# A change to a kernel

A Trainium2 kernel in Tile for eight cores. Each change is traced through the code before it is run; then its result is given, and at the end why.

## The inputs

From the reference program:

~~~python
kernel_name = 'mk_xattn_ffn_d1_seqx_r8_f20e63'
~~~

The reference program's inputs, by name, type and shape, before any split over the cores:

~~~text
x: bfloat16 [16, 128, 256]
fside_S2_0: bfloat16 [128]
ctx_2048: bfloat16 [16, 128, 256]
L0_xattn_k: bfloat16 [16, 256]
L0_ffn_w_gate: bfloat16 [256, 8]
L0_ffn_w1: bfloat16 [8, 256, 512]
L0_ffn_w3: bfloat16 [8, 256, 512]
L0_ffn_w2: bfloat16 [8, 512, 256]
~~~

## The kernel

This version passes the check below.

~~~python
import numpy as np
import ml_dtypes
from concourse import mybir
import concourse.bass as bass
from concourse.libnrt import PhysicalAddress, logical_to_physical_core_id
from concourse.kernels.custom_comms.operand import get_peer_info
F32 = mybir.dt.float32
BF = mybir.dt.bfloat16
ALU = mybir.AluOpType
AF = mybir.ActivationFunctionType
CORES = ("core_a", "core_b", "hbm")
EPS = 1e-5
C = 64
def input_shard_spec():
    return {
        "x": (None, CORES, None),
        "ctx_2048": (None, CORES, None),
        "fside_S2_0": (CORES,),
        "L0_xattn_k": (CORES, None),
    }
def phys_of(arm, q):
    lg = arm.logical - arm.logical % 8 + q
    return PhysicalAddress.from_phys(logical_to_physical_core_id(lg, arm.node_id_4), node_id=arm.node_id_4)
def const_table():
    t = np.zeros((128, 128 * 4 + 64 + 8), np.float32)
    p = np.arange(128)[:, None]
    m = np.arange(128)[None, :]
    t[:, 0:128] = p == m
    t[:, 128:256] = p + m == 127
    t[:, 256:384] = (p % 16) == (m % 16)
    t[:, 384:512] = p <= m
    t[:, 512:576] = np.arange(1, 65)[None, :]
    t[:, 576:584] = -2e-7 * np.arange(8)[None, :]
    return t.astype(ml_dtypes.bfloat16)
def kernel(tc, ins, outs):
    nc = tc.nc
    x, ctx, kk, bias = ins["x"], ins["ctx_2048"], ins["L0_xattn_k"], ins["fside_S2_0"]
    wg, w1, w3, w2 = ins["L0_ffn_w_gate"], ins["L0_ffn_w1"], ins["L0_ffn_w3"], ins["L0_ffn_w2"]
    out = outs[0]
    V = nc.vector
    ctab = nc.inline_tensor(const_table())
    zero = nc.inline_tensor(np.zeros((2, 128), ml_dtypes.bfloat16))
    with (
        tc.sbuf_pool(name="const", bufs=1) as cp,
        tc.sbuf_pool(name="work", bufs=2) as wp,
        tc.tile_pool(name="dr", bufs=1, space=bass.MemoryType.DRAM) as dp,
        tc.psum_pool(name="pbig", bufs=4) as pbig,
        tc.psum_pool(name="pt", bufs=2) as pt,
        tc.psum_pool(name="pacc", bufs=1) as pacc,
    ):
        pad = dp.tile([2, 384], BF, name="pad")
        ct = cp.tile([128, 584], BF, name="ct")
        sk = cp.tile([128, 2], BF, name="sk")
        wgs = cp.tile([128, 2, 8], BF, name="wgs")
        xs = [cp.tile([128, 256], BF, name="xs%d" % h) for h in range(2)]
        cs = [cp.tile([128, 256], BF, name="cs%d" % h) for h in range(2)]
        def rows(t, h):
            return t[:, h * 8:(h + 1) * 8, :].rearrange("b i l -> i b l")
        nc.scalar.dma_start(out=pad[:, 128:384], in_=kk[:, :])
        nc.sync.dma_start(out=xs[0][:], in_=rows(x, 0))
        nc.gpsimd.dma_start(out=pad[:, 0:128], in_=zero[:, :])
        nc.sync.dma_start(out=xs[1][:], in_=rows(x, 1))
        nc.gpsimd.dma_start(out=ct[:, 0:256], in_=ctab[:, 0:256])
        nc.sync.dma_start(out=cs[0][:], in_=rows(ctx, 0))
        nc.sync.dma_start(out=cs[1][:], in_=rows(ctx, 1))
        nc.gpsimd.dma_start(out=wgs[:], in_=wg[:, :].rearrange("(k p) e -> p k e", p=128))
        nc.gpsimd.dma_start(out=ct[:, 256:584], in_=ctab[:, 256:584])
        for h in range(2):
            nc.gpsimd.dma_start(out=sk[:, h:h + 1], in_=bias[h * 8:h * 8 + 8].unsqueeze(1).unsqueeze(2).to_broadcast([8, 16, 1]))
        warm = cp.tile([128, 512], BF, name="warm")
        V.memset(warm[:].bitcast(mybir.dt.uint32), 0)
        epsb = cp.tile([128, 1], F32, name="epsb")
        V.memset(epsb[:], EPS)
        ones = cp.tile([128, 128], BF, name="ones")
        V.memset(ones[:], 1.0 / 256)
        rcv = [cp.tile([128, 8, 256], BF, name="rcv%d" % h) for h in range(2)]
        V.memset(rcv[0][:].bitcast(mybir.dt.uint32), 0)
        V.memset(rcv[1][:, 0:4, :].bitcast(mybir.dt.uint32), 0)
        nc.gpsimd.memset(rcv[1][:, 4:8, :].bitcast(mybir.dt.uint32), 0)
        with tc.collective(replica_groups=[list(range(8))], shared_outs=[rcv[0][:], rcv[1][:]], sems=2) as cc, tc.manual_schedule():
            body(tc, nc, cp, wp, dp, pbig, pt, pacc, rcv, cc, ctab, pad, ct, sk, wgs, xs, cs, warm, epsb, ones,
                 w1, w3, w2, out)
def body(tc, nc, cp, wp, dp, pbig, pt, pacc, rcv, cc, ctab, pad, ct, sk, wgs, xs, cs, warm, epsb, ones, w1, w3, w2, out):
    V, S, T, G, D = nc.vector, nc.scalar, nc.tensor, nc.gpsimd, nc.sync
    gt = [cp.tile([128, 256], BF, name="gt%d" % h) for h in range(2)]
    gn = [cp.tile([128, 256], BF, name="gn%d" % h) for h in range(2)]
    w1s = [cp.tile([128, 2, 2, 512], BF, name="w1s%d" % q) for q in range(4)]
    w3s = [cp.tile([128, 2, 2, 512], BF, name="w3s%d" % q) for q in range(4)]
    w2s = [cp.tile([128, 2, 4, 256], BF, name="w2s%d" % q) for q in range(4)]
    def load_w(q):
        D.dma_start(out=w1s[q][:], in_=w1[2 * q:2 * q + 2].rearrange("e (k p) i -> p e k i", p=128))
        D.dma_start(out=w3s[q][:], in_=w3[2 * q:2 * q + 2].rearrange("e (k p) i -> p e k i", p=128))
        D.dma_start(out=w2s[q][:], in_=w2[2 * q:2 * q + 2].rearrange("e (k p) i -> p e k i", p=128))
    for h in range(2):
        p0 = pad[:]
        D.dma_start(out=gt[h][:], in_=bass.AP(p0.tensor, p0.offset + h * 384 + 1, [[1, 128], [1, 256]]))
    for q in range(4):
        load_w(q)
    S.preload_act_table_set("natural_log_exp_and_others")
    ident = ct[:, 0:128]
    flipm = ct[:, 128:256]
    bmask = ct[:, 256:384]
    tri = ct[:, 384:512]
    iota1 = ct[:, 512:576]
    tie = ct[:, 576:584]
    skf = cp.tile([128, 2], F32, name="skf")
    mh = [cp.tile([128, 128], BF, name="mh%d" % h) for h in range(2)]
    acc = [pacc.tile([128, 512], F32, name="acc%d" % h) for h in range(2)]
    res = [cp.tile([128, 256], F32, name="res%d" % h) for h in range(2)]
    xn = [cp.tile([128, 256], BF, name="xn%d" % h) for h in range(2)]
    P = [[cp.tile([128, 2, C], BF, name="P%d%d" % (h, q)) for q in range(4)] for h in range(2)]
    PTs = [cp.tile([128, 4, 128], BF, name="PTs%d" % h) for h in range(2)]
    wgh = cp.tile([128, 2, 2, 8], BF, name="wgh")
    z = [dict(), dict()]
    def warmup(n, w=512):
        wt = pbig.tile([128, 512], F32, name="wt", tag="big")
        for i in range(n):
            T.matmul(wt[:, 0:w], warm[:, 0:128], warm[:, 0:w], start=True, stop=True)
    def ln_stats(h):
        st = wp.tile([128, 6], F32, name="st")
        mv = wp.tile([128, 2], F32, name="mv")
        rs = wp.tile([128, 1], F32, name="rs")
        V.bn_stats(st[:], xs[h][:])
        V.bn_aggr(mv[:], st[:])
        S.activation(rs[:], mv[:, 1:2], AF.Ln, bias=epsb[:])
        S.activation(rs[:], rs[:], AF.Exp, scale=-0.5)
        z[h].update(mv=mv, rs=rs)
    def ln_apply(h):
        v = cp.tile([128, 256], BF, name="v%d" % h)
        V.tensor_scalar(out=v[:], in0=xs[h][:], scalar1=z[h]["mv"][:, 0:1], scalar2=z[h]["rs"][:, 0:1], op0=ALU.subtract, op1=ALU.mult)
        z[h]["v"] = v
    def trans(h, src, name, evac):
        tp = pt.tile([128, 2, 128], BF, name="tp", tag="t")
        for s in range(2):
            T.transpose(tp[:, s, :], src[:, s * 128:(s + 1) * 128], ident)
        o = cp.tile([128, 2, 128], BF, name="%s%d" % (name, h))
        evac(o[:], tp[:])
        z[h][name] = o
    def toeplitz(h, evac):
        gp = pt.tile([128, 256], F32, name="gp", tag="t")
        T.matmul(gp[:], flipm, gt[h][:], start=True, stop=True)
        evac(gn[h][:], gp[:])
    def gate_prep():
        gm = acc[1][:, 256:264]
        for s in range(2):
            T.matmul(gm, ones[:], wgs[:, s, :], start=s == 0, stop=s == 1)
        wf = wp.tile([128, 2, 8], F32, name="wf")
        V.tensor_tensor(out=wf[:], in0=wgs[:], in1=gm.unsqueeze(1).to_broadcast([128, 2, 8]), op=ALU.subtract)
        V.tensor_scalar(out=wf[:], in0=wf[:], scalar1=1.0 / 30.0, scalar2=None, op0=ALU.mult)
        G.tensor_copy(wgh[:, 0], wf[:])
        G.tensor_tensor(out=wgh[:, 1], in0=wf[:], in1=wgh[:, 0], op=ALU.subtract)
    def kvm(h, s, E=V):
        kv = cp.tile([128, 8, 8, 16], BF, name="kv%d%d" % (h, s))
        E.tensor_tensor(
            out=kv[:],
            in0=z[h]["vT"][:, s, :].rearrange("p (i b) -> p i b", i=8).unsqueeze(2).to_broadcast([128, 8, 8, 16]),
            in1=z[h]["cT"][:, s, :].rearrange("p (j b) -> p j b", j=8).unsqueeze(1).to_broadcast([128, 8, 8, 16]),
            op=ALU.mult)
        z[h]["kv%d" % s] = kv
    def vxm(h):
        vx = wp.tile([128, 256], BF, name="vx")
        G.tensor_tensor(out=vx[:], in0=z[h]["v"][:], in1=cs[h][:], op=ALU.mult)
        z[h]["vx"] = vx
    def upm(h):
        up = pt.tile([128, 256], F32, name="up", tag="t")
        T.matmul(up[:], mh[h][:], z[h]["vx"][:], start=True, stop=True)
        z[h]["up"] = up
    def pum(h):
        pu = wp.tile([128, 256], BF, name="pu")
        V.tensor_tensor(out=pu[:], in0=z[h]["up"][:], in1=cs[h][:], op=ALU.mult)
        z[h]["pu"] = pu
    def resid(h):
        T.matmul(acc[h][:, 0:256], ident, xs[h][:], start=True, stop=False)
    def skipsum(h):
        T.matmul(acc[h][:, 0:256], ident, z[h]["pu"][:], start=False, stop=True)
    def conv(h, s, c):
        y = pbig.tile([128, 4, 8, 16], F32, name="y", tag="big")
        def sl(t):
            return z[h]["kv%d" % t][:, 4 * c:4 * c + 4].rearrange("p i j b -> p (i j b)")
        yo = y[:].rearrange("p i j b -> p (i j b)")
        if s == 0:
            T.matmul(yo, gn[h][:, 0:128], sl(0), start=True, stop=True)
        else:
            T.matmul(yo, gn[h][:, 128:256], sl(0), start=True, stop=False)
            T.matmul(yo, gn[h][:, 0:128], sl(1), start=False, stop=True)
        z[h]["y%d%d" % (s, c)] = y
    def ycopy(h, s, c):
        yb = wp.tile([128, 4, 8, 16], BF, name="yb", bufs=4)
        S.copy(yb[:], z[h]["y%d%d" % (s, c)][:])
        z[h]["y%d%d" % (s, c)] = yb
    def prod(h, s, c):
        src = z[h]["y%d%d" % (s, c)]
        pr = wp.tile([128, 4, 8, 16], BF, name="pr", bufs=4)
        V.tensor_tensor(
            out=pr[:], in0=src[:],
            in1=z[h]["cT"][:, s, c * 64:(c + 1) * 64].rearrange("p (i b) -> p i b", i=4).unsqueeze(2).to_broadcast([128, 4, 8, 16]),
            op=ALU.mult)
        z[h]["pr%d%d" % (s, c)] = pr
    def isum(h, s, c):
        pr = z[h]["pr%d%d" % (s, c)]
        for i in range(4):
            T.matmul(acc[h][:, s * 128:(s + 1) * 128], pr[:, i].rearrange("p j b -> p (j b)"), ident, start=False, stop=False)
    def r_sb(h):
        sb = wp.tile([128, 256], BF, name="sb")
        S.copy(sb[:], acc[h][:, 0:256])
        z[h]["sb"] = sb
    def r_res(h):
        S.copy(res[h][:], acc[h][:, 0:256])
    def r_stats(h):
        sb = z[h]["sb"]
        st = wp.tile([128, 6], F32, name="st2")
        mv = wp.tile([128, 2], F32, name="mv2")
        V.bn_stats(st[:], sb[:])
        z[h].update(mv2=mv, st2=st)
    def r_aggr(h):
        V.bn_aggr(z[h]["mv2"][:], z[h]["st2"][:])
    def r_trans(h, evac=S.copy):
        trans(h, z[h]["sb"], "sT", evac)
    def r_logits(h):
        lg = acc[h][:, 256:264]
        for s in range(2):
            for u in range(2):
                T.matmul(lg, z[h]["sT"][:, s, :], wgh[:, u, s, :], start=s == 0 and u == 0, stop=s == 1 and u == 1)
        z[h]["lg"] = lg
    def r_pick(h, fill=()):
        fill = list(fill)
        def gap():
            if fill:
                fill.pop(0)()
        mv, lg = z[h]["mv2"], z[h]["lg"]
        I32 = mybir.dt.int32
        ve, nv, y0, a1, y1, a2, y2 = [wp.tile([128, 1], F32, name="nw%d" % i) for i in range(7)]
        nr, m8 = [wp.tile([128, 8], F32, name="rt%d" % i) for i in range(2)]
        mask = wp.tile([128, 8], BF, name="mask")
        V.tensor_scalar(out=ve[:], in0=mv[:, 1:2], scalar1=EPS, scalar2=None, op0=ALU.add)
        V.tensor_scalar(out=nv[:], in0=mv[:, 1:2], scalar1=EPS, scalar2=-0.5, op0=ALU.add, op1=ALU.mult)
        V.tensor_scalar(out=y0[:].bitcast(I32), in0=ve[:].bitcast(I32), scalar1=-0.5, scalar2=float(0x5F3759DF), op0=ALU.mult, op1=ALU.add)
        V.scalar_tensor_tensor(out=a1[:], in0=y0[:], scalar=nv[:, 0:1], in1=y0[:], op0=ALU.mult, op1=ALU.mult)
        V.scalar_tensor_tensor(out=nr[:], in0=lg, scalar=y0[:, 0:1], in1=tie, op0=ALU.mult, op1=ALU.add)
        V.scalar_tensor_tensor(out=y1[:], in0=a1[:], scalar=1.5008909, in1=y0[:], op0=ALU.add, op1=ALU.mult)
        gap()
        V.max(m8[:], nr[:])
        V.scalar_tensor_tensor(out=a2[:], in0=y1[:], scalar=nv[:, 0:1], in1=y1[:], op0=ALU.mult, op1=ALU.mult)
        V.tensor_scalar(out=mask[:], in0=nr[:], scalar1=m8[:, 1:2], scalar2=None, op0=ALU.is_ge)
        gap()
        V.scalar_tensor_tensor(out=y2[:], in0=a2[:], scalar=1.5000006, in1=y1[:], op0=ALU.add, op1=ALU.mult)
        gap()
        z[h].update(mask=mask, rs2=y2)
    def r_xn(h):
        V.tensor_scalar(out=xn[h][:], in0=z[h]["sb"][:], scalar1=z[h]["mv2"][:, 0:1], scalar2=z[h]["rs2"][:, 0:1], op0=ALU.subtract, op1=ALU.mult)
    def r_cum(h):
        cum = acc[h][:, 264:272]
        T.matmul(cum, tri, z[h]["mask"][:], start=True, stop=True)
        z[h]["cum"] = cum
    def r_key(h):
        key = wp.tile([128, 8], BF, name="key")
        V.tensor_tensor(out=key[:], in0=z[h]["cum"], in1=z[h]["mask"][:], op=ALU.mult)
        z[h]["key"] = key
    def r_tanh(h):
        t = wp.tile([128, 8], F32, name="rt2")
        S.activation(t[:], z[h]["lg"], AF.Tanh, scale=z[h]["rs2"][:, 0:1])
        z[h]["t"] = t
    def r_P(h, q, E=V):
        E.tensor_tensor(
            out=P[h][q][:],
            in0=iota1.unsqueeze(1).to_broadcast([128, 2, C]),
            in1=z[h]["key"][:, 2 * q:2 * q + 2].unsqueeze(2).to_broadcast([128, 2, C]),
            op=ALU.is_equal)
    def r_w0(h):
        t = z[h]["t"]
        tm, d = [wp.tile([128, 8], F32, name="rw%d" % i) for i in range(2)]
        V.max(tm[:], t[:])
        G.tensor_scalar(out=d[:], in0=t[:], scalar1=tm[:, 0:1], scalar2=None, op0=ALU.subtract)
        z[h]["d"] = d
    def r_w1(h):
        th, den = [wp.tile([128, 8], F32, name="rv%d" % i) for i in range(2)]
        S.activation(th[:], z[h]["d"][:], AF.Tanh, scale=15.0)
        G.tensor_scalar(out=den[:], in0=th[:], scalar1=-1.0, scalar2=1.0, op0=ALU.mult, op1=ALU.add)
        z[h].update(th=th, den=den)
    def r_w2(h):
        th, den = z[h]["th"], z[h]["den"]
        ed = wp.tile([128, 8], F32, name="ed")
        ssum = wp.tile([128, 1], F32, name="ssum")
        z[h].update(ed=ed, ssum=ssum)
        return [
            lambda: V.reciprocal(den[:], den[:]),
            lambda: V.scalar_tensor_tensor(out=ed[:], in0=th[:], scalar=1.0, in1=den[:], op0=ALU.add, op1=ALU.mult, accum_out=ssum[:]),
            lambda: V.reciprocal(ssum[:], ssum[:]),
        ]
    def r_w3(h):
        ed, ssum = z[h]["ed"], z[h]["ssum"]
        w = wp.tile([128, 8], BF, name="w")
        G.tensor_scalar(out=w[:], in0=ed[:], scalar1=ssum[:, 0:1], scalar2=None, op0=ALU.mult)
        PW = [wp.tile([128, 2, C], BF, name="PW%d" % q) for q in range(4)]
        for q in range(4):
            G.tensor_tensor(out=PW[q][:], in0=P[h][q][:], in1=w[:, 2 * q:2 * q + 2].unsqueeze(2).to_broadcast([128, 2, C]), op=ALU.mult)
        z[h]["PW"] = PW
    def r_PT(h):
        ptp = pt.tile([128, 4, 128], BF, name="ptp", tag="t")
        for q in range(4):
            T.transpose(ptp[:, q, :], z[h]["PW"][q][:].rearrange("p e c -> p (e c)"), ident)
        V.tensor_copy(PTs[h][:], ptp[:])
    U = [(0, 0), (1, 0), (2, 0), (0, 1), (1, 1), (3, 0), (2, 1), (3, 1)]
    f = {}
    def gather(k):
        if k >= len(U):
            return
        q, h = U[k]
        xgp = pt.tile([128, 2, 128], F32, name="xgp", tag="t")
        for s in range(2):
            T.matmul(xgp[:, s, :], xn[h][:, s * 128:(s + 1) * 128], P[h][q][:].rearrange("p e c -> p (e c)"), start=True, stop=True)
        xg = wp.tile([128, 2, 128], BF, name="xg", bufs=3)
        S.copy(xg[:], xgp[:])
        f[k, "xg"] = xg
    def hid(k, mid=None):
        if k >= len(U):
            return
        q, h = U[k]
        xg = f[k, "xg"]
        h1 = pbig.tile([128, 2, 4, C], F32, name="h1", tag="big")
        h3 = pbig.tile([128, 2, 4, C], F32, name="h3", tag="big")
        sg = wp.tile([128, 2, 4, C], BF, name="sg")
        for hp, ws in ((h1, w1s[q]), (h3, w3s[q])):
            for e in range(2):
                for ib in range(4):
                    for s in range(2):
                        T.matmul(hp[:, e, ib, :], ws[:, e, s, ib * 128:(ib + 1) * 128], xg[:, s, e * C:(e + 1) * C], start=s == 0, stop=s == 1)
            if hp is h1:
                S.activation(sg[:], h1[:], AF.Silu)
                if mid is not None:
                    mid()
        f[k, "h3"], f[k, "sg"] = h3, sg
    def gate(k):
        if (k, "hh") in f:
            return
        h3, sg = f[k, "h3"], f[k, "sg"]
        hh = wp.tile([128, 2, 4, C], BF, name="hh")
        V.tensor_tensor(out=hh[:], in0=h3[:], in1=sg[:], op=ALU.mult)
        f[k, "hh"] = hh
    def down(k):
        q, h = U[k]
        gate(k)
        hh = f[k, "hh"]
        yp = pt.tile([128, 256], F32, name="yp", tag="t")
        for ib in range(4):
            for e in range(2):
                T.matmul(yp[e * C:(e + 1) * C, :], hh[:, e, ib, :], w2s[q][:, e, ib, :], start=ib == 0, stop=ib == 3)
        ys = wp.tile([128, 256], BF, name="ys", bufs=4)
        S.copy(ys[:], yp[:])
        f[k, "ys"] = ys
    def scatter(k):
        if k < 0:
            return
        q, h = U[k]
        n = [u[1] for u in U[:k]].count(h)
        T.matmul(acc[h][:, 256:512], PTs[h][:, q, :], f[k, "ys"][:], start=n == 0, stop=n == 3)
        if n == 3:
            V.tensor_tensor(out=rcv[h][:, 0, :], in0=acc[h][:, 256:512], in1=res[h][:], op=ALU.add)
            send(h)
    def send(h):
        for arm in tc.SwitchCoreId(engines=[mybir.EngineType.Pool]):
            r = arm.logical % 8
            if r != 0:
                info = get_peer_info(arm.pa, phys_of(arm, 0))
                cc.remote_dma(rcv[h][:, r, :], rcv[h][:, 0, :], remote_sem=cc.sems[h], pid=info.peer_pid,
                              routing_id=info.peer_routing_id, dma_engine_mask=info.peer_dma_mask)
            else:
                cc.wait_entry_barrier(synchronizes=[])
                tot = sum(bin(get_peer_info(phys_of(arm, q), arm.pa).peer_dma_mask).count("1") for q in range(1, 8))
                cc.wait_inc(cc.sems[h], tot, acquire=[rcv[h][:]])
        D.dma_start(
            out=out[:, :, :].rearrange("b (c h j) l -> h j b c l", c=8, h=2, j=8)[h],
            in_=rcv[h][:])
    warmup(7)
    ln_stats(0)
    ln_apply(0)
    ln_stats(1)
    trans(0, cs[0], "cT", V.tensor_copy)
    warmup(1, 256)
    trans(0, z[0]["v"], "vT", V.tensor_copy)
    G.tensor_copy(skf[:], sk[:])
    G.tensor_scalar(out=mh[0][:], in0=bmask, scalar1=skf[:, 0:1], scalar2=None, op0=ALU.mult)
    vxm(0)
    kvm(0, 0)
    toeplitz(0, S.copy)
    trans(1, cs[1], "cT", S.copy)
    kvm(0, 1)
    ln_apply(1)
    G.tensor_scalar(out=mh[1][:], in0=bmask, scalar1=skf[:, 1:2], scalar2=None, op0=ALU.mult)
    vxm(1)
    conv(0, 0, 0)
    conv(0, 0, 1)
    gate_prep()
    conv(0, 1, 0)
    conv(0, 1, 1)
    prod(0, 0, 0)
    ycopy(0, 0, 1)
    trans(1, z[1]["v"], "vT", S.copy)
    kvm(1, 1, G)
    ycopy(0, 1, 0)
    ycopy(0, 1, 1)
    upm(0)
    prod(0, 0, 1)
    resid(0)
    isum(0, 0, 0)
    isum(0, 0, 1)
    toeplitz(1, S.copy)
    S.preload_act_table_set("silu_and_others")
    prod(0, 1, 0)
    isum(0, 1, 0)
    prod(0, 1, 1)
    pum(0)
    isum(0, 1, 1)
    skipsum(0)
    resid(1)
    upm(1)
    kvm(1, 0)
    r_sb(0)
    r_res(0)
    pum(1)
    r_stats(0)
    r_aggr(0)
    r_trans(0)
    conv(1, 0, 0)
    conv(1, 0, 1)
    r_logits(0)
    ycopy(1, 0, 0)
    ycopy(1, 0, 1)
    conv(1, 1, 0)
    r_pick(0)
    conv(1, 1, 1)
    r_cum(0)
    r_xn(0)
    r_key(0)
    ycopy(1, 1, 0)
    ycopy(1, 1, 1)
    r_P(0, 0)
    gather(0)
    prod(1, 0, 0)
    r_P(0, 1)
    prod(1, 0, 1)
    gather(1)
    isum(1, 0, 0)
    prod(1, 1, 0)
    prod(1, 1, 1)
    hid(0, lambda: isum(1, 0, 1))
    isum(1, 1, 0)
    isum(1, 1, 1)
    skipsum(1)
    r_tanh(0)
    for q in range(2, 4):
        r_P(0, q)
    r_sb(1)
    gate(0)
    r_stats(1)
    r_w0(0)
    hid(1, lambda: r_trans(1, V.tensor_copy))
    r_w1(0)
    r_aggr(1)
    r_res(1)
    gather(2)
    r_logits(1)
    r_pick(1, r_w2(0))
    down(0)
    r_w3(0)
    hid(2, lambda: r_cum(1))
    gate(1)
    r_xn(1)
    r_key(1)
    r_P(1, 0)
    r_P(1, 1)
    down(1)
    gather(3)
    r_tanh(1)
    gate(2)
    for q in range(2, 4):
        r_P(1, q)
    r_w0(1)
    r_PT(0)
    hid(3)
    r_w1(1)
    for op in r_w2(1):
        op()
    r_w3(1)
    gather(4)
    down(2)
    scatter(0)
    scatter(1)
    hid(4)
    gather(5)
    down(3)
    scatter(2)
    hid(5, lambda: r_PT(1))
    gather(6)
    down(4)
    scatter(3)
    hid(6)
    gather(7)
    down(5)
    scatter(4)
    hid(7)
    down(6)
    scatter(5)
    down(7)
    scatter(6)
    scatter(7)
~~~

## The check

Each version is built for the chip and then run in the instruction-level simulator with its race detector on. The run must end, and the outputs must be finite and agree with the reference within bounds. A version can fail by a data race, a semaphore race, a deadlock, NaN or inf, wrong values, a read of memory that it has not written, or a refusal by the build. The simulator fills memory that was never written with NaN and refuses most reads of bytes that still belong to an earlier tile. Tile gives a tile its slot at its first write; tiles of one tag take their slots in the order in which the code first writes them, while other ready work may be reordered; a deadlock over slots is found when the kernel is built.

## Change 1, to the kernel above

~~~diff
--- before.py
+++ after.py
@@ -11,6 +11,7 @@
 CORES = ("core_a", "core_b", "hbm")
 EPS = 1e-5
 C = 64
+LIMIT_BITS = 0x42800000
 def input_shard_spec():
     return {
         "x": (None, CORES, None),
@@ -290,6 +291,7 @@
     def r_w3(h):
         ed, ssum = z[h]["ed"], z[h]["ssum"]
         w = wp.tile([128, 8], BF, name="w")
+        z[h]["w"] = w
         G.tensor_scalar(out=w[:], in0=ed[:], scalar1=ssum[:, 0:1], scalar2=None, op0=ALU.mult)
         PW = [wp.tile([128, 2, C], BF, name="PW%d" % q) for q in range(4)]
         for q in range(4):
@@ -357,6 +359,48 @@
         if n == 3:
             V.tensor_tensor(out=rcv[h][:, 0, :], in0=acc[h][:, 256:512], in1=res[h][:], op=ALU.add)
             send(h)
+    def count_over():
+        cnt = acc[1][0:1, 272:288]
+        for h in range(2):
+            T.matmul(cnt[:, h * 8:(h + 1) * 8], tri[:, 127:128], z[h]["mask"][:], start=True, stop=True)
+        most = wp.tile([1, 1], F32, name="most")
+        V.tensor_reduce(out=most[:], in_=cnt, op=ALU.max, axis=mybir.AxisListType.X)
+        z[0]["most"] = most
+    def load_over():
+        z[0]["over"] = nc.values_load(
+            z[0]["most"][:].bitcast(mybir.dt.int32),
+            engines=[mybir.EngineType.PE, mybir.EngineType.DVE, mybir.EngineType.Activation])
+    def late_tokens():
+        with tc.If(z[0]["over"] > LIMIT_BITS):
+            xT = wp.tile([128, 2, 2, 128], BF, name="xT")
+            wo = wp.tile([128, 2, 8], F32, name="wo")
+            for h in range(2):
+                tp = pt.tile([128, 2, 128], BF, name="tp", tag="t")
+                for s in range(2):
+                    T.transpose(tp[:, s, :], xn[h][:, s * 128:(s + 1) * 128], ident)
+                S.copy(xT[:, :, h, :], tp[:])
+                V.scalar_tensor_tensor(out=wo[:, h, :], in0=z[h]["key"][:], scalar=float(C), in1=z[h]["w"][:], op0=ALU.is_gt, op1=ALU.mult)
+            for q in range(4):
+                for e in range(2):
+                    hh = wp.tile([128, 4, 256], BF, name="hho")
+                    for ip in range(2):
+                        hp = []
+                        for n, ws in (("h1", w1s[q]), ("h3", w3s[q])):
+                            t = pbig.tile([128, 2, 256], F32, name=n, tag="big")
+                            for j in range(2):
+                                ib = 2 * ip + j
+                                for s in range(2):
+                                    T.matmul(t[:, j, :], ws[:, e, s, ib * 128:(ib + 1) * 128], xT[:, s].rearrange("p h t -> p (h t)"), start=s == 0, stop=s == 1)
+                            hp.append(t)
+                        sg = wp.tile([128, 2, 256], BF, name="sgo")
+                        S.activation(sg[:], hp[0][:], AF.Silu)
+                        V.tensor_tensor(out=hh[:, 2 * ip:2 * ip + 2, :], in0=hp[1][:], in1=sg[:], op=ALU.mult)
+                    for h in range(2):
+                        yp = pt.tile([128, 256], F32, name="yp", tag="t")
+                        for ib in range(4):
+                            T.matmul(yp[:], hh[:, ib, h * 128:(h + 1) * 128], w2s[q][:, e, ib, :], start=ib == 0, stop=ib == 3)
+                        ex = 2 * q + e
+                        V.scalar_tensor_tensor(out=res[h][:], in0=yp[:], scalar=wo[:, h, ex:ex + 1], in1=res[h][:], op0=ALU.mult, op1=ALU.add)
     def send(h):
         for arm in tc.SwitchCoreId(engines=[mybir.EngineType.Pool]):
             r = arm.logical % 8
@@ -469,6 +513,7 @@
     r_key(1)
     r_P(1, 0)
     r_P(1, 1)
+    count_over()
     down(1)
     gather(3)
     r_tanh(1)
@@ -486,10 +531,12 @@
     down(2)
     scatter(0)
     scatter(1)
+    load_over()
     hid(4)
     gather(5)
     down(3)
     scatter(2)
+    late_tokens()
     hid(5, lambda: r_PT(1))
     gather(6)
     down(4)
~~~

### Trace

1. Hunks in order.
 - `LIMIT_BITS = 0x42800000`: a new constant.
 - `z[h]["w"] = w`: a handle to the existing `wp` tile "w" is kept.
 - `count_over`: two matmuls into `acc[1][0:1, 272:288]`, then a VectorE reduction into the new `wp` tile "most".
 - `load_over`: a register load from "most" on PE, DVE and Activation.
 - `late_tokens`: a `tc.If` with new `wp` tags "xT", "wo", "hho", "sgo", tags "t" of `pt` and "big" of `pbig`, and a read-modify-write of `res[h]`.
 - Three call sites: `count_over()` after `r_P(1, 1)`, `load_over()` after `scatter(1)`, `late_tokens()` after `scatter(2)`.

2. Constant. 64.0 in fp32 has exponent 133 and zero mantissa: 133 × 2^23 = 0x42800000. Counts are non-negative, and non-negative fp32 values order as their integer bits do. `over > LIMIT_BITS` therefore means a count above 64, which matches `C = 64`. Closed.

3. Operands of `count_over`. `tri[:, 127:128]` is `p <= 127`, a column of ones, [128, 1] bf16. `z[h]["mask"]` is [128, 8] bf16. The product is [1, 8] for each h, at columns 272:280 and 280:288. Mask 0 comes from `r_pick(0)`, mask 1 from `r_pick(1, r_w2(0))`; both are called before `count_over()`. Tag "mask" has two bufs and only two tiles are made, so both still hold their own data. Each of the 16 cells is written by a matmul before `V.tensor_reduce` reads it.

4. Does `start=True` harm something else in bank `acc[1]`? The Trainium skill's PSUM page says the flag clears written-bits, not data, over the 2 KiB bank and the quadrants written; here that is quadrant 0. The groups there are columns 0:256 (closed by `skipsum(1)`), `lg` at 256:264 (closed in `r_logits(1)`) and `cum` at 264:272 (closed by `r_cum(1)`). All precede on PE, and no later matmul accumulates onto them. The second count matmul clears the first one's bits but keeps its data. `r_tanh(1)` later reads `lg` data, which is unchanged.
 The next group is `scatter(3)`, k=3 with U[3]=(0,1), n=0, `start=True` over 256:512. It overwrites the counts, after the reduction in code order on the same tile, so the tile dependency orders it.
 PE writing the counts, ACT reading `lg` and DVE reading `cum` share a bank, but they are accesses to one tile, and same-bank pairs of two engines within a tensor are serialized. No conflict.

5. The reduction: one PSUM input [1, 16], F32 output [1, 1], along X, by max. That is legal on VectorE. `values_load` takes a 4-byte view of the same 4 bytes, written by that reduction. The body of the If uses `T`, `S` and `V` only; the three engines listed are exactly these. No Pool or SP instruction sits in the block, so no engine branches without the register. Closed as far as the printed lines show; how `values_load` bounds the value is not printed.

6. Operands in `late_tokens`. `xT` is [p, s, h, t]; `S.copy(xT[:, :, h, :], tp[:])` has [128,2,128] on both sides, and the two passes over h fill it. The transposes write bf16 with unit step and even counts. `wo` uses `z[h]["key"]` (tag "key", two tiles, two bufs) and `z[h]["w"]` (two tiles, two bufs, written by Pool in `r_w3(0)` and `r_w3(1)`, both before). For a token at rank 65 the comparison gives 1 and `wo` = w; at rank 64 it gives 0. The bf16 key is exact up to 128.

7. Trips, 4 × 2 × 2. First: q=0, e=0, ip=0, ib=0 and 1; `t[:, j, :]` is 256 fp32, and two of them fill one bank. j=0 closes on s=1 before j=1 starts, so the bit clear is harmless. Middle: q=2, e=0, ip=1 writes `hh[:, 2:4, :]`. Last: q=3, e=1, ip=1, ib=3 slices `384:512` of 512. The moving operand `xT[:, s]` is 256 contiguous columns. `yp` is [128 tokens, 256] and sums four ib. `ex` runs to 7, inside `wo`'s 8 columns. The product of `yp` (PSUM) and `wo` adds `res[h]` (SBUF): one PSUM tensor, in place at identical addresses.

8. `res` timing. `r_res(0)` and `r_res(1)` precede. The readers are `scatter(5)` for h=0 (k=0,1,2,5) and `scatter(7)` for h=1 (3,4,6,7), both after the If. The addition therefore neither comes late nor doubles.

9. Slots: can the If wait for something issued after it? `pbig` has four slots. `hid(4)` made h1 and h3; its h1 is released after Silu, while h3 lives until `gate(4)` inside `down(4)`, which comes after `late_tokens()`. `down(3)` has gated h3 of k=3. One slot is thus held across the whole If, and three remain. Each ip needs two. The first pair takes two; the next h1 may take the third; the next h3 follows the release of the first h1 by its Silu. 32 tiles pass this way if slots come from the pool of free ones, which is the stated allocation. A strict rotation would reach the held slot and hang, but the allocator takes any free slot.
 `pt`: xgp of `gather(5)` and yp of `down(3)` are copied out before; two slots serve tp and yp in turn, each read inside the block. No `pt` tile stays live across the If.

10. Are live tiles hit through shared `wp` tags? sg of k=4 is live in tag "sg"; the new code uses "sgo" and "hho". Nothing is taken from live tags.
 Growth is 2 × (1024 + 64 + 2048 + 1024 + small), about 8.3 KB per partition. The weights take 48 KB and the other tiles far less than the remainder of about 208 KiB. Fits.

11. Weights: `w1s[3]`, `w3s[3]` and `w2s[3]` are first read in the If rather than in `hid(5)` and `down(5)`. Their DMAs were issued early on SP and depend on nothing in the block, so no cycle arises. If the branch is skipped, the later readers still need their own waits; Tile generates these, and the block is one scheduled unit.

12. Activation set: Silu and Copy run under `silu_and_others`, already preloaded. No Exp or Ln follows. Closed.

13. Values. If no count passes 64, `res` is untouched and the result equals the passing version. With 128 tokens, two picks and eight experts the mean is 32, so the skipped path is the likely one. If taken, the added term is the missing weighted expert output, by step 7. Both paths agree with a reference that keeps all tokens.

14. Weighing: no fault follows. The riskiest new access is the "big" allocation inside the If with h3 of k=4 held; it closes on the free-pool allocation and on `S.activation(sg[:], hp[0][:], AF.Silu)` releasing slots inside the block. Next is the count written into `acc[1]`, closed by the groups having ended and `scatter(3)` coming later. What remains is the builder's handling of a conditional within `tc.manual_schedule()`. The forecast is a pass.

Verdict before the run: it passes the check (chance of passing: 71 in 100).

### Result

The version deadlocked.

~~~text
concourse.bass_interp.DeadlockException: Deadlock detected!
Tile h1_802 (needed by I-788, BassTileConditionalBlock from kernel.py::374) is waiting for a slot of tag 'big' of pool 'pbig' (bufs=4); only 1 of that tag's slots is held (by h3_734), but this control-flow block can't start until as many are free as its body uses.
If the tiles on a line above must be live at the same time, raise bufs= for their tag or give some of them another tag.
Core 0, ins I-1116, InstMatmult from kernel.py::329 deadlocked waiting for instruction I-788, BassTileConditionalBlock from kernel.py::374 to start in instruction I-1116
Core 0, ins I-1116, InstMatmult from kernel.py::329 deadlocked waiting for instruction I-1094, InstMatmult from kernel.py::393 to start in instruction I-1116
Core 0, ins I-1117, InstMatmult from kernel.py::329 deadlocked waiting for instruction I-1094, InstMatmult from kernel.py::393 to start in instruction I-1117
Core 0, ins I-1117, InstMatmult from kernel.py::329 deadlocked waiting for instruction I-1116, InstMatmult from kernel.py::329 to start in instruction I-1117
Core 0, ins I-1118, InstMatmult from kernel.py::329 deadlocked waiting for instruction I-1117, InstMatmult from kernel.py::329 to start in instruction I-1118
Core 0, ins I-1120, InstMatmult from kernel.py::329 deadlocked waiting for instruction I-1094, InstMatmult from /opt
~~~

## Trying a fix

The message says that the conditional block of `late_tokens()` cannot start until as many 'big' slots of `pbig` are free as its body uses, and that h3_734 holds one of the four. The body asks for four: its h1/h3 pairs are 32 tiles in all. At that point `down(3)` has gated k=3 and Silu has read h1 of k=4, so the held tile is likely h3 of `hid(4)`. Its only reader is `gate(4)`, called inside `down(4)`, after the If; the two wait for each other. The inserted `late_tokens()` call between `scatter(2)` and `hid(5, ...)` set this off. A repair can end h3's life before the block. Calling `gate(4)` first does so without more PSUM, of which all eight banks are taken.

~~~diff
--- before.py
+++ after.py
@@ -537,4 +537,5 @@
     down(3)
     scatter(2)
+    gate(4)
     late_tokens()
     hid(5, lambda: r_PT(1))
~~~

After `gate(4)` all four 'big' slots are free, and `down(4)` finds `hh` stored and skips its own gate. Tag "hh" has two slots; k=2 and k=3 are already consumed, so k=4 fits. Both slots of tag "t" are free, since `gather(5)` and `down(3)` have copied out. The remaining risk is a second fault that the deadlock hid, in `values_load` or the conditional itself; a pass is the likelier outcome. Chance of passing: 82 in 100.

The patched version passed the check.

The run confirms that `gate(4)` before the block ends the deadlock; it does not show whether the branch was taken, and the patched version was not run on a chip. The patch cures the fault for the check and keeps the change whole. It gives up issuing that VectorE multiply after the block. Reusing one pair of "big" tiles inside `late_tokens()` should be another mend, since the body would then use two slots with three free.

## Why change 1 failed

Tile schedules an `If` with its body as one discrete unit, and the message adds that the slots the body uses must be free before it starts. A release that comes after the block in the schedule cannot serve it. Before the change no conditional took "big" tiles: `hid(5)` asked for two with one held, and `down(4)` released that one in plain straight-line order.

On a chip. The build stops while the instructions are being ordered, so no program exists and nothing reaches a chip.

The trace in hindsight. Step 9 found the right tile and lifetime ("One slot is thus held across the whole If, and three remain") and then went wrong: "32 tiles pass this way if slots come from the pool of free ones". It assumed that the body could start with three slots and recycle them tile by tile, as straight-line code does. The alternative it weighed, strict rotation, was not the rule either. The code showed both the demand and the late `gate(k)` inside `down(4)`.

Step 14 closed the risk of the "big" allocation on the same claim and is false with it. Its remaining doubt, the conditional within `tc.manual_schedule()`, did not stop the patched version. The byte sums of step 10 and the `scatter` order of steps 4 and 8 recount correctly. The patched version's pass agrees with the values of step 13, but does not show which of its two paths ran.

To carry over. When a change puts tile allocations inside a Tile conditional, compare the slots its body uses per tag (here all four of "big") with those still held by tiles whose last reader comes after the block. Recycling among separate tiles inside the body did not let this block start with fewer.
